# A change to a kernel

A Trainium2 kernel in raw Bass. Each change is traced through the code before it is run; then its result is given, and at the end why.

## The kernel

This version passes the check below. Parts that the changes do not touch are left out, as marked.

~~~python
from contextlib import ExitStack
import concourse.bass as bass
from concourse import mybir
F32 = mybir.dt.float32
F32R = mybir.dt.float32r
I32 = mybir.dt.int32
BF16 = mybir.dt.bfloat16
ALU = mybir.AluOpType
ACT = mybir.ActivationFunctionType
AX = mybir.AxisListType
P = 128
D = 256
KT = D // P
H, HD = 16, 16
WIN = 64
GT = 256
TPG = GT // P
BPG = GT // WIN
HPT = P // HD
QH = HPT // 2
E = 8
# ... lines 22 to 24 left out
K = 2
ZR = D + 2
def expert_tiles(T):
    return -(-((K * T + E * (P - 1)) // P) // 8) * 8
# ... lines 29 to 35 stand in the diff
def layer(nc, x, wqkvo, wgate, bias, wffn, identity, consts, out):
    T = x.shape[0]
    NT = T // P
    NG = T // GT
    GPB = 1024 // GT
    XC = 8
    NS = wffn.shape[1] - E
    NTS = expert_tiles(T)
    REGION = T + P
    GA = 5
    NU = 3
    NW = E + NS
    at, NCONST = constants(T)
    with ExitStack() as ctx:
        def sb(name, shape, dt=F32):
            return ctx.enter_context(nc.sbuf_tensor(name, shape, dt))
        def sem(name):
            return ctx.enter_context(nc.semaphore(name))
        def f(ap):
            return ap.bitcast(F32)
# ... lines 56 to 59 left out
        wF = [sb(f"wF{a}", [P, E + NS, 6 * P], F32R) for a in range(2)]
# ... lines 61 to 64 left out
        probs = sb("probs", [P, 2, KT * HPT * WIN])
# ... lines 66 to 83 left out
        identf = sb("identf", [P, P])
# ... lines 85 to 87 left out
        onesf = sb("onesf", [P, P])
        logits = sb("logits", [P, NT, E])
# ... lines 90 to 92 left out
        before = sb("before", [P, P], BF16)
# ... lines 94 to 100 left out
        picked = sb("picked", [P, K + 1, TPG, E])
        slots = sb("slots", [P, TPG, E])
        slot = sb("slot", [P, GPB, K, TPG], I32)
        fill = sb("fill", [P, ZR])
        fill_at = sb("fill_at", [P, E], I32)
        counts = sb("counts", [P, 4, E])
# ... lines 107 to 113 stand in the diff
        ps = ctx.enter_context(nc.psum_tensor("ps", [P, 8, 512], F32))
        S = [ps[:, 2 * i:2 * i + 2, :] for i in range(2)]
        yo = vm[:, :, :, :, :].rearrange("p a t h d -> p (a t h d)").rearrange("p (b c) -> p b c", b=8)
        vtflat = vt[:, :, :, :, :].rearrange("p a t h d -> p (a t h d)")
        hf = vtflat[:, 0:NU * GT].rearrange("p (a c) -> p a c", a=NU)
        sg = vtflat[:, NU * GT:2 * NU * GT].rearrange("p (a c) -> p a c", a=NU)
        h1 = vtflat[:, 1536:1536 + 4 * P].rearrange("p (a b c) -> p a b c", a=2, b=2)
        ya = [flat[:, c:c + K * TPG * D].rearrange("p (t j d) -> p j t d", j=K, t=TPG) for flat, n in (
            (bd[:, :, :, :, :, :].rearrange("p a m n h q -> p (a m n h q)"), 4),
            (z[:, :, :, :].rearrange("p g t c -> p (g t c)"), 2), (wraw, 2))
# ... lines 124 to 130 stand in the diff
        few = probs[:, 1, 704:704 + E * NT].rearrange("p (e k) -> p e k", e=E)
        def const(name):
            return cst[:, at[name][0]:at[name][0] + at[name][1]]
# ... lines 134 to 137 left out
        zt_order = [g % 2 for g in range(GA)] + [(g - GA) % 5 for g in range(GA, NG)]
        zt_of = [(zt_places[n], s_zt[n], 16 * (zt_order[:g].count(n) + 1)) for g, n in enumerate(zt_order)]
        PV, RT, BANK_A, BANK_B = 4, 5, 6, 7
# ... lines 141 to 173 left out
        s_oTh, s_oTl = sem("oT_hi"), sem("oT_lo")
        s_wo, s_x2 = sem("attention_out_in_psum"), sem("x2_ready")
        s_zTp, s_zTh, s_zTl = sem("zT_in_psum"), sem("zT_hi"), sem("zT_lo")
        s_lgp, s_lg = sem("logits_in_psum"), sem("logits_ready")
        s_zst = sem("zT_stored")
        s_tok = sem("tokens_numbered")
# ... lines 180 to 185 stand in the diff
        s_T, s_zh, s_zl = sem("rows_transposed"), sem("rows_hi"), sem("rows_lo")
        s_g1, s_s1, s_h1 = sem("tile_gate_up"), sem("tile_silu"), sem("tile_hidden")
        s_hT, s_hTh, s_hTl = sem("hidden_transposed"), sem("hiddenT_hi"), sem("hiddenT_lo")
        s_d1, s_y1, s_ds = sem("tile_out"), sem("tile_scaled"), sem("tile_places")
        s_ya = [sem(f"expert_rows_{i}") for i in range(NY)]
        s_yy, s_cb = sem("expert_rows_together"), sem("expert_rows_added")
        s_wG = sem("router_weights_split")
        s_esc = sem("router_scores")
# ... lines 194 to 200 stand in the diff
        zT_dram = nc.dram_tensor("zT_scratch", (NG, P, 2 * KT * GT), F32, kind="Internal").ap()
        def wait_apart(eng, s, value):
# ... lines 203 to 206 left out
        def after(eng, s, value):
            if not isinstance(value, int) or value > 0:
                eng.wait_ge(s, value)
# ... lines 210 to 216 left out
        def sweep_tiles(eng, tile, begin=None):
# ... lines 218 to 224 left out
        def later(q, m, d):
            return 8 * q + m + d, q + (m + d) // 8, (m + d) % 8
        XPC = NT // XC
        with nc.Block() as block:
            @block.sync
            def _(eng):
# ... lines 231 to 233 left out
                eng.dma_start(identf[:, :], identity).then_inc(s_id, 16)
# ... lines 235 to 246 left out
                def load_weights(w):
                    after(eng, s_wFl, 2 * (w - 1))
# ... lines 249 to 254 stand in the diff
                        eng.dma_start(shift[32 * part:P:64, pb, :].rearrange("m (a c) -> m a c", c=32),
                                      negs[32 * part:32 * part + 32, pb, :]).then_inc(s_mr[pb], 16)
                def store_zt(G):
                    eng.wait_ge(s_zTl, G + 1)
                    eng.wait_ge(s_zTh, G + 1)
                    dst = zT_dram[G] if isinstance(G, int) else zT_dram[bass.ds(G, 1), :, :].rearrange("o p c -> p (o c)")
# ... lines 261 to 272 left out
                def epilogue():
                    eng.wait_ge(s_S, BPG * NG)
                    eng.wait_ge(s_zst, 32)
                    for g in range(2):
                        eng.dma_start(f(zt_of[g][0]), zT_dram[g].rearrange("p (a k c) -> p a k c", a=2, k=KT)
                                      ).then_inc(zt_of[g][1], 16)
# ... lines 279 to 286 left out
                for e in range(E):
                    row = eng.snap(fill_regs[e], min_val=0, max_val=E * REGION - P)
                    eng.dma_start(z_slots[bass.ds(row, P), :], fill[:, :]).then_inc(s_fill, 16)
                eng.dma_start(z_slots[E * REGION:E * REGION + P, :], fill[:, :]).then_inc(s_fill, 16)
                eng.wait_ge(s_fill, 16 * (E + 1))
                for c in range(GPB):
                    eng.wait_ge(s_sc[c], 64 * NG // GPB)
# ... lines 294 to 320 left out
            def _(eng):
                count = [0]
                def chain(ins):
                    count[0] += 1
                    ins.then_inc(s_pool, 1)
                    eng.wait_ge(s_pool, count[0])
# ... lines 327 to 351 left out
                chain(eng.tensor_copy(before[:, :], const("before")))
# ... lines 353 to 419 left out
            def _(eng):
                def product(out, lhsT, rhs, start, stop, skip=False):
                    for n, (a, b) in enumerate(((0, 0), (0, 1), (1, 0))):
                        mm = eng.matmul(out, lhsT(a), rhs(b), start=start and n == 0,
                                        stop=stop and n == 2, skip_group_check=skip)
                    return mm
                def bank(n):
                    return ps[:, n, :].rearrange("p (a c) -> p a c", a=2)
                def transposes(src, out_bank, s_done):
                    for k in range(KT):
                        for t in range(TPG):
                            mm = eng.transpose(bank(out_bank)[:, k, t * P:(t + 1) * P],
# ... lines 432 to 436 left out
                def q_of(G, chunks=range(KT), ks=range(KT)):
                    if 0 in chunks and 0 in ks:
                        eng.wait_ge(s_yTl, G + 1)
                    for m in chunks:
                        for k in ks:
                            mm = product(bank(BANK_A)[:, m, :], lambda a: wA[:, a, 0, k, m * P:(m + 1) * P],
# ... lines 443 to 445 left out
                def k_of(G, chunks=range(KT), ks=range(KT), to=BANK_A):
                    if 0 in chunks and 0 in ks and to == BANK_A:
                        eng.wait_ge(s_qs, G + 1)
                    for m in chunks:
                        for k in ks:
                            mm = product(bank(to)[:, m, :], lambda a: wA[:, a, 1, k, m * P:(m + 1) * P],
# ... lines 452 to 455 left out
                def v_of(G, tiles=range(TPG), ks=range(KT), read=s_k):
                    if 0 in tiles and 0 in ks:
                        eng.wait_ge(read, G + 1)
                    for t in tiles:
                        for k in ks:
                            mm = product(bank(BANK_A)[:, t, :], lambda a: yT[:, a, k, t * P:(t + 1) * P],
# ... lines 462 to 464 left out
                def scores_of(b, par, n, mask):
# ... lines 466 to 470 left out
                    for m in range(KT):
                        for c in range(2):
                            mm = eng.matmul(S[n % 2][:, c, m * QH * WIN:(m + 1) * QH * WIN],
# ... lines 474 to 482 left out
                def shift_of(b, g, n):
                    eng.wait_ge(s_mr[n % 2], 32 * (2 * g + n // 2 + 1))
                    for c in range(2):
                        mm = eng.matmul(S[n % 2][:, c, :], onesb[64 * c:64 * c + 64, :], shift[64 * c:64 * c + 64, n % 2, :],
                                        start=False, stop=True, skip_group_check=True)
                    mm.then_inc(s_M, 1)
                def pv_of(b, par, n, wait):
# ... lines 490 to 493 left out
                    for r in range(2 * KT):
                        for i in range(4):
                            h = HPT * (r % 2) + 4 * (r // 2) + i
                            mm = eng.matmul(pv[32 * i:32 * i + 32, r, :], v[:, par, n // 2, h, :],
                                            probs[:, n % 2, h * WIN:(h + 1) * WIN], start=True, stop=True)
                    mm.then_inc(s_pv, 1)
                def pvT_of(b):
                    eng.wait_ge(s_pvc, b + 1)
                    for c in range(KT):
                        mm = eng.transpose(ps[:, PV, (KT + c) * P:(KT + c + 1) * P], pvs[:, c * P:(c + 1) * P],
                                           identf[:, :])
                    mm.then_inc(s_pvT, 1)
                def oT_of(b):
                    eng.wait_ge(s_o, b + 1)
                    eng.transpose(o_T, o[:, :], identf[:, :]).then_inc(s_oTp, 1)
                def wo_of(G, tiles=range(TPG)):
# ... lines 510 to 512 left out
                    for t in tiles:
                        for c in range(2):
                            mm = product(bank(BANK_B)[:, t, :], lambda a: oT[:, a, c, 2 * t:2 * t + 2, :].rearrange("p b q -> p (b q)"),
                                         lambda b: wA[:, b, 3, c, :], c == 0, c == 1)
                        mm.then_inc(s_wo, 1)
                def zT_of(G, c):
                    eng.wait_ge(s_x2, TPG * (G + 1))
                    eng.wait_ge(s_yz[1], TPG * (G + 1))
                    after(eng, s_lg, G)
                    transposes(z[:, c], BANK_B, s_zTp)
                def logits_of(G, tiles=range(TPG)):
                    if 0 in tiles:
                        eng.wait_ge(s_zTl, G + 1)
                    for t in tiles:
                        for k in range(KT):
                            for a in range(2):
                                mm = eng.matmul(ps[:, BANK_B, 16 * t:16 * t + 16], zT[:, a, k, t * P:(t + 1) * P],
                                                wG[:, a, k, :, :].rearrange("p a e -> p (a e)"),
                                                start=(k == 0 and a == 0), stop=(k == KT - 1 and a == 1))
                    if TPG - 1 in tiles:
                        mm.then_inc(s_lgp, 1)
                def places_of(G):
                    eng.wait_ge(s_rk, 8 * (G + 1))
                    after(eng, s_ix, G)
                    one = [sel[:, bass.ds(TPG * G + t, 1), :].rearrange("p o e -> p (o e)") for t in range(TPG)]
                    out = [ps[:, RT, 256 + E * t:256 + E * (t + 1)] for t in range(TPG)]
                    eng.matmul(out[0], before[:, :], one[0], start=True, stop=False)
                    eng.matmul(out[0], onesb[:, :], seen[:, :], start=False, stop=True)
                    eng.matmul(out[1], before[:, :], one[1], start=True, stop=False)
                    eng.matmul(out[1], onesb[:, :], one[0], start=False, stop=False)
                    eng.matmul(out[1], onesb[:, :], seen[:, :], start=False, stop=True).then_inc(s_cum, 1)
                def step(g, turn, place, par, old, ahead):
                    for n in range(BPG):
                        b = BPG * g + n
                        n2, par2 = (n + 1) % BPG, par if n < BPG - 1 else 1 - par
                        if ahead or n < BPG - 1:
# ... lines 549 to 554 left out
                            first = n == BPG - 1 and place == GPB - 1
# ... lines 556 to 598 left out
                def prologue():
# ... lines 600 to 614 left out
                    scores_of(0, 0, 0, mask_first)
                    eng.wait_ge(s_v, 1)
# ... lines 617 to 685 stand in the diff
                    eng.wait_ge(s_zin[m], 16 * (q + 1))
                    after(eng, s_zl, t - 1)
# ... lines 688 to 695 stand in the diff
                        mm = product(ps[:, m % 2, 0:2 * P], lambda a: z1[:, m % 2, a, k * P:(k + 1) * P],
                                     lambda b: weights(e, b, 2 * k * P, 2 * (k + 1) * P), k == 0, k == KT - 1)
                    mm.then_inc(s_g1, 1)
                def hidden_T(t, q, m):
                    eng.wait_ge(s_h1, t + 1)
                    if isinstance(t, int) and t == 1:
# ... lines 702 to 709 stand in the diff
                    after(eng, s_y1, t - 1)
                    product(ps[:, 2 + m % 2, 0:D], lambda a: hT[:, m % 2, a, :],
                            lambda b: weights(e, b, 4 * P, 6 * P), True, True).then_inc(s_d1, 1)
                def tile(q, m, first, last):
# ... lines 714 to 735 stand in the diff
                    if i + 2 < NS * NG:
                        gate_up(i + 2)
                    down(i)
            @block.scalar
            def _(eng):
                def flat(ap):
                    return ap.rearrange("p a k c -> p (a k c)")
                def hi_of(dst, src_bank, s_in, s_out, G):
                    eng.wait_ge(s_in, G + 1)
                    eng.copy(dst, ps[:, src_bank, :].rearrange("p (a c) -> p a c", a=2)).then_inc(s_out, 1)
                def v_copy(G, par, parts=(0, 1, 2, 3)):
# ... lines 747 to 752 left out
                    if 1 in parts:
                        eng.copy(vm[64:P, par, :, :, 0:HD], src[0:64])
                        eng.copy(vm[0:64, par, 1, :, 0:HD], src[64:P, 0])
                        eng.copy(vm[0:64, 1 - par, 0, :, 0:HD], src[64:P, 1]).then_inc(s_v, 1)
                def q_copy(G):
                    eng.wait_ge(s_qp, G + 1)
                    eng.copy(qs[:, :], ps[:, BANK_A, :]).then_inc(s_qs, 1)
# ... lines 760 to 767 left out
                def k_copy(G, par, at=BANK_A):
                    eng.wait_ge(s_kp, G + 1)
                    eng.copy(kT[:, par, :, 1:BPG + 1, :].rearrange("p k b c -> p k (b c)"),
                             ps[:, at, :].rearrange("p (a c) -> p a c", a=2)).then_inc(s_k, 1)
# ... lines 772 to 777 left out
                def pv_copy(b):
                    eng.wait_ge(s_pv, b + 1)
                    eng.copy(pvs[:, :], pv.rearrange("p r q -> p (r q)")).then_inc(s_pvc, 1)
# ... lines 781 to 787 left out
                def step(g, turn, place, par, old, ahead):
                    for n in range(BPG):
# ... lines 790 to 804 left out
                        if n == 3 and 2 <= g < NW + 2:
                            w = g - 2
                            eng.wait_ge(s_wf[w % 2], 16 * (w // 2 + 1))
                            eng.copy(wF[0][:, weights_at(w), :], wraw_of[:, w % 2, :]).then_inc(s_wFh, 1)
# ... lines 809 to 816 left out
                        if n == 1 and ahead:
                            q_by_heads(g + 1, 1 - par, (3,))
                            eng.wait_ge(s_k, g + 1)
                            eng.copy(kT[:, 1 - par, :, 0, :], kT[:, par, :, BPG, :]).then_inc(s_halo, 1)
                        if n == 2 and ahead:
                            v_copy(g + 1, 1 - par, (1, 2, 3))
                def prologue():
# ... lines 824 to 834 left out
                    k_copy(0, 0, BANK_B)
                    q_by_heads(0, 0, (0, 1), 1)
# ... lines 837 to 879 stand in the diff
                    after(eng, s_g1, t - 1)
                    eng.copy(z1[:, m % 2, 0, :], ps[:, 4 + m % 2, 0:D]).then_inc(s_zh, 1)
# ... lines 882 to 885 left out
                for n in range(2, 5):
                    g = GA + n
                    eng.dma_start(f(zt_of[g][0]), zT_dram[g].rearrange("p (a k c) -> p a k c", a=2, k=KT)
                                  ).then_inc(zt_of[g][1], 16)
                def silu(t, q, m):
                    eng.wait_ge(s_g1, t + 1)
                    after(eng, s_h1, t - 1)
                    eng.activation(h1[:, m % 2, 0, :], ps[:, m % 2, 0:P], ACT.Silu).then_inc(s_s1, 1)
                def hidden_hi(t, q, m):
                    eng.wait_ge(s_hT, t + 1)
                    after(eng, s_d1, t - 1)
                    eng.copy(hT[:, m % 2, 0, :], ps[:, 6 + m % 2, 0:P]).then_inc(s_hTh, 1)
                def scaled(t, q, m):
# ... lines 899 to 901 left out
                    eng.activation(yo[:, m, :], ps[:, 2 + m % 2, 0:D], ACT.Copy, scale=w).then_inc(s_y1, 1)
                def tile(q, m, first, last):
                    if not (last and m >= 6):
                        rows_hi(*later(q, m, 2))
                    if not (last and m == 7):
                        silu(*later(q, m, 1))
                    hidden_hi(*later(q, m, 0))
                    if not (first and m == 0):
                        scaled(*later(q, m, -1))
                silu(0, 0, 0)
# ... lines 912 to 923 stand in the diff
                    eng.wait_ge(s_in, G + 1)
                    eng.tensor_tensor(dst, ps[:, src_bank, :].rearrange("p (a c) -> p a c", a=2), f(hi),
                                      ALU.subtract).then_inc(s_out, 1)
                def statistics(which, G):
                    for t in range(TPG):
                        eng.bn_stats(stats[:, which, t, :], xs[:, bass.ds(TPG * G + t, 1), :].rearrange("p o d -> p (o d)")
# ... lines 930 to 933 left out
                def normalise(which, G, c=0):
                    eng.wait_ge(s_rs[which], G + 1)
                    for t in range(TPG):
                        eng.tensor_scalar((y, z[:, c])[which][:, t, 0:D],
                                          xs[:, bass.ds(TPG * G + t, 1), :].rearrange("p o d -> p (o d)"),
                                          mv[:, which, t, 0:1], rstd[:, which, t:t + 1], ALU.subtract, ALU.mult
                                          ).then_inc(s_yz[which], 1)
                    if which == 1:
                        eng.tensor_copy(z[:, c, :, D], cst[:, bass.ds(TPG * G, TPG)]).then_inc(s_tok, 1)
# ... lines 943 to 946 left out
                def neg_max(b, n):
# ... lines 948 to 953 left out
                    eng.tensor_tensor(negs[32:64, n % 2, :], negm[:, n % 2, :], negs[0:32, n % 2, :],
                                      ALU.subtract).then_inc(s_nl, 1)
                def o_of(b):
# ... lines 957 to 959 left out
                    eng.tensor_tensor(o[:, :].rearrange("p (h d) -> p h d", h=HPT), pvT[:, :, 0:HD],
                                      rden[:, :].unsqueeze(2).to_broadcast([P, HPT, HD]), ALU.mult).then_inc(s_o, 1)
                def oT_lo(b, n):
                    eng.wait_ge(s_oTh, b + 1)
                    eng.tensor_tensor(oT[:, 1, :, n, :], o_T.rearrange("p (c q) -> p c q", c=2), f(oT[:, 0, :, n, :]),
                                      ALU.subtract).then_inc(s_oTl, 1)
                def residual(G):
                    eng.wait_ge(s_wo, TPG * (G + 1))
                    for t in range(TPG):
                        xt = xs[:, TPG * G + t, :]
                        eng.tensor_tensor(xt, xt, ps[:, BANK_B, t * D:(t + 1) * D], ALU.add).then_inc(s_x2, 1)
# ... lines 971 to 994 left out
                def ranks(G):
                    link(eng.tensor_tensor(cmp_gt[:, :, :, :], cmp_gt[:, :, :, :], cmp_eq[:, :, :, :], ALU.add), 8 * G + 5)
                    link(eng.tensor_reduce(rank[:, :, :], cmp_gt[:, :, :, :], AX.X, ALU.add), 8 * G + 6)
                    after(eng, s_ix, G - 1)
                    eng.tensor_scalar(sel[:, bass.ds(TPG * G, TPG), :], rank[:, :, :], 1.0 * K, None,
                                      ALU.is_lt).then_inc(s_rk, 1)
                    eng.tensor_tensor(chosen[:, G % 2, :, :, :], rank[:, :, :].unsqueeze(1).to_broadcast([P, K, TPG, E]),
                                      const("choice").unsqueeze(2).unsqueeze(3).to_broadcast([P, K, TPG, E]),
                                      ALU.is_equal).then_inc(s_rk, 1)
# ... lines 1004 to 1057 left out
                def prologue():
# ... lines 1059 to 1065 left out
                    def weights_lo(w):
                        eng.wait_ge(s_wA, w + 1)
                        eng.tensor_tensor(wA[:, 1, w, :, :].rearrange("p k c -> p (k c)"), wraw[:, w * 512:(w + 1) * 512],
                                          f(wA[:, 0, w, :, :]).rearrange("p k c -> p (k c)"), ALU.subtract).then_inc(s_wAl, 1)
# ... lines 1070 to 1077 left out
                    for h in range(2, QH):
                        eng.tensor_scalar(bd[:, 0, :, :, h, :], qs[:, :].rearrange("p (m n q) -> p m n q", m=KT, n=BPG),
                                          const("quad")[:, h:h + 1], None, ALU.mult).then_inc(s_bd2, 1)
# ... lines 1081 to 1089 left out
                    eng.tensor_copy(wG[:, 0, :, 0, :], graw[:, :, :]).then_inc(s_wG, 1)
                    eng.tensor_copy(wG[:, 1, :, 0, :], graw[:, :, :]).then_inc(s_wG, 1)
                    eng.wait_ge(s_wG, 3)
# ... lines 1093 to 1117 stand in the diff
                    chain(eng.tensor_copy(tokens, ps[:, RT, 288:288 + E]))
                    eng.tensor_tensor(fill_at[:, :], tokens, const("region"), ALU.add).then_inc(s_fo, 1)
                    chain(eng.tensor_tensor(few, tokens.unsqueeze(2).to_broadcast([P, E, NT]),
                                           const("tile_rows").unsqueeze(1).to_broadcast([P, E, NT]), ALU.is_gt))
                    chain(eng.tensor_reduce(tiles, few, AX.X, ALU.add))
                    chain(eng.tensor_tensor(few[:, :, 0:E], tiles.unsqueeze(1).to_broadcast([P, E, E]),
# ... lines 1124 to 1142 stand in the diff
                    chain(eng.tensor_tensor(esc, esc, sel[:, :, :], ALU.mult))
                    chain(eng.tensor_reduce(token_sum, esc, AX.X, ALU.add))
                def weight_sums():
                    chain(eng.tensor_scalar(token_sum, token_sum, 1e-8, None, ALU.add))
                    chain(eng.reciprocal(token_sum, token_sum))
                    chain(eng.tensor_tensor(esc, esc, token_sum.unsqueeze(2).to_broadcast([P, NT, E]), ALU.mult))
                    eng.tensor_reduce(wsum, esc.rearrange("p t e -> p e t"), AX.X, ALU.add).then_inc(s_cs, 1)
                def mean_weights():
                    eng.wait_ge(s_tot, 1)
# ... lines 1152 to 1211 stand in the diff
                    eng.tensor_tensor(z1[:, m % 2, 1, :], ps[:, 4 + m % 2, 0:D], f(z1[:, m % 2, 0, :]),
                                      ALU.subtract).then_inc(s_zl, 1)
                def hidden(t, q, m):
                    eng.wait_ge(s_s1, t + 1)
                    after(eng, s_hT, t - 1)
                    eng.tensor_tensor(h1[:, m % 2, 1, :], h1[:, m % 2, 0, :], ps[:, m % 2, P:2 * P], ALU.mult).then_inc(s_h1, 1)
                def hidden_lo(t, q, m):
                    eng.wait_ge(s_hTh, t + 1)
                    eng.tensor_tensor(hT[:, m % 2, 1, :], ps[:, 6 + m % 2, 0:P], f(hT[:, m % 2, 0, :]),
                                      ALU.subtract).then_inc(s_hTl, 1)
                def destinations(t, q, m):
                    eng.wait_ge(s_zin[m], 16 * (q + 1))
                    after(eng, s_ysc[m], 16 * q)
                    eng.tensor_scalar(dest[:, m:m + 1], zin[:, m, D + 1:D + 2], tile_e[:, t:t + 1], zin[:, m, D:D + 1],
                                      ALU.not_equal, ALU.add).then_inc(s_ds, 1)
                def tile(q, m, first, last):
# ... lines 1228 to 1232 left out
                    destinations(*later(q, m, 0))
                rows_lo(0, 0, 0)
                rows_lo(1, 0, 1)
                accumulate(GA - 1)
                hidden(0, 0, 0)
                sweep_tiles(eng, tile)
                def combined(g):
                    eng.wait_ge(s_yy, g + 1)
# ... lines 1241 to 1258 stand in the diff
    from concourse import mybir as my
    from concourse.bass_utils import run_bass_kernel_spmd
    def transposed(w):
        return w.T.reshape(KT, P, w.shape[0]).transpose(1, 0, 2)
# ... lines 1263 to 1268 left out
    def expert(gate, up, down):
# ... lines 1270 to 1275 left out
    T = x.shape[0] * x.shape[1]
    e, p = np.arange(E), np.arange(P)
    values = {
        "token": K * (p[:, None] + P * np.arange(T // P)),
        "before": p[:, None] < p,
        "region": e * (T + P),
        "expert": e,
        "lower": (e[:, None] > e).reshape(-1),
        "upto": (e[:, None] >= e).reshape(-1),
        "tile_rows": P * np.arange(T // P),
# ... lines 1286 to 1291 stand in the diff
    for name, (c, w) in at.items():
        consts[:, c:c + w] = values[name]
    arrays = {
# ... lines 1295 to 1298 left out
        "wffn": np.stack(ffn, 1),
# ... lines 1300 to 1309 left out
~~~

## The check

Each version is built for the chip and then run in the instruction-level simulator with its race detector on. The run must end, and the outputs must be finite and agree with the reference within bounds. A version can fail by a data race, a semaphore race, a deadlock, NaN or inf, wrong values, a read of memory that it has not written, or a refusal by the build. The simulator fills memory that was never written with NaN and refuses most reads of bytes that still belong to an earlier tile.

## Change 1, to the kernel above

~~~diff
--- before.py
+++ after.py
@@ -29,7 +29,7 @@
 def constants(T):
     at, c = {}, 0
     for name, n in (("token", T // P), ("before", P), ("region", E), ("expert", E), ("lower", E * E),
-                    ("upto", E * E), ("tile_rows", T // P), ("tile", expert_tiles(T)), ("choice", K), ("quad", HPT // 2)):
+                    ("upto", E * E), ("tile_rows", T // P), ("tile", expert_tiles(T)), ("choice", K), ("quad", HPT // 2), ("index", 1)):
         at[name] = (c, n)
         c += n
     return at, c
@@ -107,7 +107,7 @@
         tile_e, tile_w = sb("tile_e", [P, NTS]), sb("tile_w", [P, NTS])
         tile_ei, tile_row = sb("tile_ei", [P, NTS + 2], I32), sb("tile_row", [P, NTS], I32)
         dest = sb("dest", [P, 8], I32)
-        hh = sb("hh", [P, NU, 2, GT], F32R)
+        wD = sb("wD", [P, NS, 2 * P])
         wAflat = wA[:, :, :, :, :].rearrange("p a w k c -> p (a w k c)")
         z1 = wAflat[:, 0:2 * 2 * D].rearrange("p (b a c) -> p b a c", b=2, a=2)
         hT = wAflat[:, 2048:2048 + 2 * 2 * P].rearrange("p (b a c) -> p b a c", b=2, a=2)
@@ -124,7 +124,9 @@
             for c in range(0, n * K * TPG * D, K * TPG * D)]
         NY = len(ya)
         zin = z[:, :, :, :].rearrange("p g t c -> p (g t) c")
-        table = [probs[:, i, 0:NTS * E].rearrange("p (t e) -> p t e", e=E) for i in range(2)]
+        fit, fit_tiles = probs[:, 0, 0:E], probs[:, 0, E:2 * E]
+        e_col, start_col, off_col, row_col, w_col = (probs[:, 0, 16 + i:17 + i] for i in range(5))
+        diag = [probs[:, 0, 64 + NTS * i:64 + NTS * (i + 1)] for i in range(3)]
         esc = probs[:, 0, 640:640 + NT * E].rearrange("p (t e) -> p t e", e=E)
         token_sum = probs[:, 0, 896:896 + NT]
         wsum = probs[:, 1, 640:640 + E]
@@ -180,6 +182,8 @@
         s_pl = sem("places_step")
         s_rk, s_cum, s_sl, s_ix, s_sc = (sem("ranking_step"), sem("places_in_psum"), sem("places_copied"),
                                          sem("slots_ready"), [sem(f"rows_scattered_{i}") for i in range(GPB)])
+        s_dg, s_tb, s_dw, s_wb = (sem("table_columns"), sem("table_in_psum"), sem("weight_column"), sem("tile_weights_in_psum"))
+        s_wD = sem("shared_down_weights_loaded")
         s_cnt, s_fo, s_fill, s_tab, s_tw = (sem("counts_in_psum"), sem("fill_places"), sem("tiles_filled"),
                                             sem("tile_table"), sem("tile_weights"))
         s_zin, s_ysc = [sem(f"rows_loaded_{i}") for i in range(8)], [sem(f"rows_out_{i}") for i in range(8)]
@@ -194,7 +198,7 @@
         s_rt, s_cs, s_tot = sem("routing_step"), sem("column_sums"), sem("totals_in_psum")
         s_wFh, s_wFl = sem("expert_weights_hi"), sem("expert_weights_lo")
         s_gu, s_sg = sem("gate_up_in_psum"), sem("silu_ready")
-        s_hf, s_hh, s_hl = sem("hidden_ready"), sem("hidden_hi"), sem("hidden_lo")
+        s_hf = sem("hidden_ready")
         s_yd, s_acc, s_out = sem("ffn_out_in_psum"), sem("rows_accumulated"), sem("out_stored")
         z_slots = nc.dram_tensor("z_slots", (E * REGION + P, ZR), F32, kind="Internal").ap()
         y_rows = nc.dram_tensor("y_rows", (K * T, D), F32, kind="Internal").ap()
@@ -249,6 +253,7 @@
                     eng.dma_start(wraw_of[:, w % 2, :], wffn[:, weights_at(w), :]).then_inc(s_wf[w % 2], 16)
                 load_weights(0)
                 load_weights(1)
+                eng.dma_start(wD[:, :, :], wffn[:, E:E + NS, 4 * P:6 * P]).then_inc(s_wD, 16)
                 def load_mrow(b, pb):
                     for part, ready in enumerate((s_nh, s_nl)):
                         eng.wait_ge(ready, b + 1)
@@ -617,69 +622,77 @@
                     yT_of(1)
                     maxima_T(0, None)
                     eng.wait_ge(s_setup, 1)
-                def gate_up(i):
+                def gate_up(i, halves=range(2)):
                     g, e = i // NS, i % NS
                     if e == 0:
                         eng.wait_ge(zt_of[g][1], zt_of[g][2])
                     after(eng, s_hf, i - 2)
-                    for c in range(2):
+                    for c in halves:
                         for k in range(KT):
                             mm = product(bank(unit_banks[i % NU])[:, c, :],
                                          lambda a: wF[a][:, E + e, (2 * k + c) * P:(2 * k + c + 1) * P],
                                          lambda b: zt_of[g][0][:, b, k, :], k == 0, k == KT - 1)
-                    mm.then_inc(s_gu, 1)
+                    if 1 in halves:
+                        mm.then_inc(s_gu, 1)
                 def down(i):
                     g, e = i // NS, i % NS
-                    eng.wait_ge(s_hl, i + 1)
+                    eng.wait_ge(s_hf, i + 1)
                     if e == 0:
                         after(eng, s_acc, g - 1)
                     for t in range(TPG):
-                        mm = product(bank(2 + (g + GA) % 2)[:, t, :], lambda a: hh[:, i % NU, a, t * P:(t + 1) * P],
-                                     lambda b: wF[b][:, E + e, 4 * P:6 * P], e == 0 and t == 0, e == NS - 1, True)
+                        mm = eng.matmul(bank(2 + (g + GA) % 2)[:, t, :], hf[:, i % NU, t * P:(t + 1) * P], wD[:, e, :],
+                                        start=e == 0 and t == 0, stop=e == NS - 1, skip_group_check=True)
                     mm.then_inc(s_yd, 1)
                 def epilogue():
                     pv_of(BPG * NG - 1, 1, BPG - 1, True)
+                    pvT_of(BPG * NG - 1)
                     logits_of(NG - 2)
-                    pvT_of(BPG * NG - 1)
+                    oT_of(BPG * NG - 1)
                     eng.wait_ge(s_wFl, 2 * NW)
-                    gate_up(0)
-                    oT_of(BPG * NG - 1)
-                    gate_up(1)
+                    eng.wait_ge(s_wD, 16)
+                    gate_up(0, (0,))
                     eng.wait_ge(s_lg, NG - 1)
                     wo_of(NG - 1)
+                    gate_up(0, (1,))
+                    gate_up(1)
+                    places_of(NG - 2)
                     gate_up(2)
-                    places_of(NG - 2)
+                    zT_of(NG - 1, GPB - 1)
                     down(0)
-                    gate_up(3)
+                    gate_up(3, (0,))
+                    logits_of(NG - 1)
+                    gate_up(3, (1,))
                     down(1)
-                    zT_of(NG - 1, GPB - 1)
                     gate_up(4)
-                    down(2)
-                    logits_of(NG - 1)
-                    gate_up(5)
-                    down(3)
                     eng.wait_ge(s_rk, 8 * NG)
                     eng.wait_ge(s_ix, NG - 1)
                     for n, column in enumerate((sel[:, NT - 2, :], sel[:, NT - 1, :], seen[:, :])):
                         mm = eng.matmul(ps[:, RT, 288:288 + E], onesb[:, :], column, start=n == 0, stop=n == 2)
                     mm.then_inc(s_cnt, 1)
                     places_of(NG - 1)
+                    down(2)
+                    gate_up(5)
+                    eng.wait_ge(s_dg, 1)
+                    eng.matmul(ps[:, BANK_B, 64:64 + 2 * NTS], onesf[:, :], probs[:, 0, 64:64 + 2 * NTS],
+                               start=True, stop=True).then_inc(s_tb, 1)
+                    down(3)
                     gate_up(6)
                     down(4)
                     gate_up(7)
+                    eng.wait_ge(s_cs, 1)
+                    eng.matmul(ps[:, BANK_B, 0:E], onesf[:, :], wsum, start=True, stop=True).then_inc(s_tot, 1)
                     down(5)
                     gate_up(8)
+                    eng.wait_ge(s_dw, 1)
+                    eng.matmul(ps[:, BANK_B, 256:256 + NTS], onesf[:, :], diag[2], start=True, stop=True).then_inc(s_wb, 1)
                     down(6)
                     gate_up(9)
-                    down(7)
-                    eng.wait_ge(s_cs, 1)
-                    eng.matmul(ps[:, BANK_B, 0:E], onesf[:, :], wsum, start=True, stop=True).then_inc(s_tot, 1)
-                    down(8)
-                    down(9)
+                    for i in range(7, NS * GA):
+                        down(i)
                 sweep(eng, step, prologue, epilogue)
-                expert_regs = [eng.alloc_register(f"expert_{m}") for m in range(8)]
-                def experts_of(first, half):
-                    eng.load(expert_regs[4 * half:4 * half + 4], tile_ei[0:1, bass.ds(first, 4)])
+                expert_regs = [eng.alloc_register(f"expert_{m}") for m in range(16)]
+                def experts_of(q):
+                    eng.load(expert_regs[8 * (q % 2):8 * (q % 2) + 8], tile_ei[0:1, bass.ds(8 * q, 8)])
                 def weights(e, a, c0, c1):
                     return wF[a][:, bass.ds(e, 1), c0:c1].rearrange("p o c -> p (o c)")
                 def rows_T(t, q, m):
@@ -688,8 +701,8 @@
                     for k in range(KT):
                         mm = eng.transpose(ps[:, 4 + m % 2, k * P:(k + 1) * P], zin[:, m, k * P:(k + 1) * P], identf[:, :])
                     mm.then_inc(s_T, 1)
-                def tile_gate_up(t, q, m, reg):
-                    e = eng.snap(expert_regs[reg % 8], min_val=0, max_val=E - 1)
+                def tile_gate_up(t, q, m):
+                    e = eng.snap(expert_regs[t % 16], min_val=0, max_val=E - 1)
                     eng.wait_ge(s_zl, t + 1)
                     after(eng, s_h1, t - 1)
                     for k in range(KT):
@@ -702,8 +715,8 @@
                         eng.wait_ge(s_tw, 1)
                     after(eng, s_hTl, t - 1)
                     eng.transpose(ps[:, 6 + m % 2, 0:P], h1[:, m % 2, 1, :], identf[:, :]).then_inc(s_hT, 1)
-                def tile_down(t, q, m, reg):
-                    e = eng.snap(expert_regs[reg % 8], min_val=0, max_val=E - 1)
+                def tile_down(t, q, m):
+                    e = eng.snap(expert_regs[t % 16], min_val=0, max_val=E - 1)
                     eng.wait_ge(s_hTl, t + 1)
                     if t < 2:
                         eng.wait_ge(s_acc, GA - 1 + t)
@@ -714,22 +727,20 @@
                     if not (last and m >= 6):
                         rows_T(*later(q, m, 2))
                     if not (last and m == 7):
-                        tile_gate_up(*later(q, m, 1), m + 1)
-                    if m == 1:
-                        experts_of(8 * q + 4, 1)
-                    if m == 5 and not last:
-                        experts_of(8 * q + 8, 0)
+                        tile_gate_up(*later(q, m, 1))
+                    if m == 1 and not last:
+                        experts_of(q + 1)
                     hidden_T(*later(q, m, 0))
                     if not (first and m == 0):
-                        tile_down(*later(q, m, -1), m + 7)
+                        tile_down(*later(q, m, -1))
                 rows_T(0, 0, 0)
                 rows_T(1, 0, 1)
-                experts_of(0, 0)
-                tile_gate_up(0, 0, 0, 0)
+                experts_of(0)
+                tile_gate_up(0, 0, 0)
                 sweep_tiles(eng, tile)
                 eng.wait_ge(s_h1, NTS)
                 gate_up(NS * GA)
-                tile_down(NTS - 1, NTS // 8 - 1, 7, 7)
+                tile_down(NTS - 1, NTS // 8 - 1, 7)
                 eng.wait_ge(s_y1, NTS)
                 gate_up(NS * GA + 1)
                 for i in range(NS * GA, NS * NG):
@@ -837,43 +848,30 @@
                     weights_hi(3)
                     v_copy(0, 0)
                     hi_of(yT[:, 0, :, :], BANK_A, s_yTp, s_yTh, 1)
+                def load_zt(i):
+                    g = i // NS
+                    for n in [n for n in range(g + 1, NG) if zt_order[n] == zt_order[g]][:1]:
+                        eng.dma_start(f(zt_of[n][0]), zT_dram[n].rearrange("p (a k c) -> p a k c", a=2, k=KT)
+                                      ).then_inc(zt_of[n][1], 16)
                 def silu_of(i):
                     eng.wait_ge(s_gu, i + 1)
                     after(eng, s_hf, i - 2)
                     eng.activation(sg[:, i % NU, :], ps[:, unit_banks[i % NU], 0:GT], ACT.Silu).then_inc(s_sg, 1)
-                def hidden_hi_of(i):
-                    eng.wait_ge(s_hf, i + 1)
-                    after(eng, s_yd, i - 2)
-                    eng.copy(hh[:, i % NU, 0, :], hf[:, i % NU, :]).then_inc(s_hh, 1)
-                    g = i // NS
                     if i % NS == NS - 1:
-                        later_groups = [n for n in range(g + 1, NG) if zt_order[n] == zt_order[g]][:1]
-                        for n in later_groups:
-                            eng.dma_start(f(zt_of[n][0]), zT_dram[n].rearrange("p (a k c) -> p a k c", a=2, k=KT)
-                                          ).then_inc(zt_of[n][1], 16)
+                        load_zt(i)
                 def epilogue():
                     zT_hi(NG - 2, True)
                     pv_copy(BPG * NG - 1)
                     oT_hi(BPG * NG - 1, BPG - 1)
-                    silu_of(0)
-                    silu_of(1)
-                    silu_of(2)
-                    hidden_hi_of(0)
-                    silu_of(3)
-                    hidden_hi_of(1)
+                    for i in range(3):
+                        silu_of(i)
                     zT_hi(NG - 1, True)
-                    silu_of(4)
-                    hidden_hi_of(2)
-                    silu_of(5)
-                    hidden_hi_of(3)
-                    for i in range(4, NS * GA - 2):
-                        silu_of(i + 2)
-                        hidden_hi_of(i)
-                        if i == 4:
-                            eng.wait_ge(s_rk, 8 * NG)
-                            eng.activation(esc, logits[:, :, :], ACT.Sigmoid).then_inc(s_esc, 1)
-                    hidden_hi_of(NS * GA - 2)
-                    hidden_hi_of(NS * GA - 1)
+                    for i in range(3, 5):
+                        silu_of(i)
+                    eng.wait_ge(s_rk, 8 * NG)
+                    eng.activation(esc, logits[:, :, :], ACT.Sigmoid).then_inc(s_esc, 1)
+                    for i in range(5, NS * GA):
+                        silu_of(i)
                 sweep(eng, step, prologue, epilogue)
                 def rows_hi(t, q, m):
                     eng.wait_ge(s_T, t + 1)
@@ -912,12 +910,8 @@
                 eng.wait_ge(s_tw, 1)
                 sweep_tiles(eng, tile)
                 scaled(NTS - 1, NTS // 8 - 1, 7)
-                silu_of(NS * GA)
-                silu_of(NS * GA + 1)
                 for i in range(NS * GA, NS * NG):
-                    if i + 2 < NS * NG:
-                        silu_of(i + 2)
-                    hidden_hi_of(i)
+                    silu_of(i)
             @block.vector
             def _(eng):
                 def lo_of(dst, hi, src_bank, s_in, s_out, G):
@@ -1093,25 +1087,19 @@
                     eng.tensor_tensor(wG[:, 0, :, 1, :], graw[:, :, :], f(wG[:, 0, :, 0, :]), ALU.subtract).then_inc(s_wG, 1)
                 def hidden_of(i):
                     eng.wait_ge(s_sg, i + 1)
-                    after(eng, s_hl, i - 2)
+                    after(eng, s_yd, i - 2)
                     u = i % NU
                     eng.tensor_tensor(hf[:, u, :], sg[:, u, :], ps[:, unit_banks[u], GT:2 * GT], ALU.mult).then_inc(s_hf, 1)
                 def accumulate(g):
                     eng.wait_ge(s_yd, NS * (g + 1))
                     xg = xs[:, TPG * g:TPG * (g + 1), :].rearrange("p t d -> p (t d)")
                     eng.tensor_tensor(xg, xg, ps[:, 2 + (g + GA) % 2, :], ALU.add).then_inc(s_acc, 1)
-                def hidden_lo_of(i):
-                    u = i % NU
-                    eng.wait_ge(s_hh, i + 1)
-                    eng.tensor_tensor(hh[:, u, 1, :], hf[:, u, :], f(hh[:, u, 0, :]), ALU.subtract).then_inc(s_hl, 1)
                 count = [0]
                 def chain(ins):
                     count[0] += 1
                     ins.then_inc(s_rt, 1)
                     eng.wait_ge(s_rt, count[0])
                 tokens, tiles, tiles_end, mean_w = (counts[:, i, :] for i in range(4))
-                def over_tiles(ap):
-                    return ap.unsqueeze(1).to_broadcast([P, NTS, E])
                 def count_tiles():
                     eng.wait_ge(s_cnt, 1)
                     eng.wait_ge(s_pv, BPG * NG)
@@ -1124,19 +1112,20 @@
                                            const("upto").rearrange("p (e f) -> p e f", e=E), ALU.mult))
                     chain(eng.tensor_reduce(tiles_end, few[:, :, 0:E], AX.X, ALU.add))
                 def tile_table():
-                    chain(eng.tensor_tensor(table[0], const("tile").unsqueeze(2).to_broadcast([P, NTS, E]),
-                                           over_tiles(tiles_end), ALU.is_ge))
-                    chain(eng.tensor_reduce(tile_e[:, :], table[0], AX.X, ALU.add))
-                    chain(eng.tensor_tensor(table[0], table[0], over_tiles(tiles), ALU.mult))
-                    chain(eng.tensor_reduce(tile_w[:, :], table[0], AX.X, ALU.add))
+                    chain(eng.tensor_scalar(fit, tiles_end, const("index"), None, ALU.is_le))
+                    chain(eng.tensor_reduce(e_col, fit, AX.X, ALU.add))
+                    chain(eng.tensor_tensor(fit_tiles, fit, tiles, ALU.mult))
+                    chain(eng.tensor_reduce(start_col, fit_tiles, AX.X, ALU.add))
+                    chain(eng.tensor_scalar(off_col, start_col, const("index"), -1.0 * P, ALU.subtract, ALU.mult))
+                    chain(eng.tensor_scalar(row_col, e_col, 1.0 * REGION, off_col, ALU.mult, ALU.add))
+                    eng.tensor_scalar(diag[0], identf[:, 0:NTS], e_col, None, ALU.mult)
+                    eng.tensor_scalar(diag[1], identf[:, 0:NTS], row_col, None, ALU.mult).then_inc(s_dg, 1)
                 def tile_places():
-                    chain(eng.tensor_tensor(tile_w[:, :], const("tile"), tile_w[:, :], ALU.subtract))
-                    chain(eng.tensor_scalar(table[0][:, :, 0], tile_e[:, :], 1.0 * REGION, None, ALU.mult))
-                    chain(eng.tensor_scalar(tile_w[:, :], tile_w[:, :], 1.0 * P, None, ALU.mult))
-                    chain(eng.tensor_tensor(tile_w[:, :], tile_w[:, :], table[0][:, :, 0], ALU.add))
                     chain(eng.memset(tile_ei[:, :], 0))
-                    chain(eng.tensor_scalar(tile_ei[:, 0:NTS], tile_e[:, :], 1.0 * (E - 1), None, ALU.min))
-                    chain(eng.tensor_scalar(tile_row[:, :], tile_w[:, :], 1.0 * E * REGION, None, ALU.min))
+                    eng.wait_ge(s_tb, 1)
+                    chain(eng.tensor_scalar(tile_row[:, :], ps[:, BANK_B, 64 + NTS:64 + 2 * NTS], 1.0 * E * REGION, None, ALU.min))
+                    chain(eng.tensor_scalar(tile_ei[:, 0:NTS], ps[:, BANK_B, 64:64 + NTS], 1.0 * (E - 1), None, ALU.min))
+                    chain(eng.tensor_copy(tile_e[:, :], ps[:, BANK_B, 64:64 + NTS]))
                     eng.memset(h1[:, 0, 0, 0:1], 0.0).then_inc(s_tab, 1)
                 def token_weights():
                     eng.wait_ge(s_esc, 1)
@@ -1152,60 +1141,54 @@
                     chain(eng.tensor_scalar(mean_w, tokens, 1.0, None, ALU.max))
                     chain(eng.reciprocal(mean_w, mean_w))
                     chain(eng.tensor_tensor(mean_w, mean_w, ps[:, BANK_B, 0:E], ALU.mult))
+                def weight_column():
+                    chain(eng.tensor_scalar(fit, const("expert"), e_col, None, ALU.is_equal))
+                    chain(eng.tensor_tensor(fit, fit, mean_w, ALU.mult))
+                    chain(eng.tensor_reduce(w_col, fit, AX.X, ALU.add))
+                    eng.tensor_scalar(diag[2], identf[:, 0:NTS], w_col, None, ALU.mult).then_inc(s_dw, 1)
                 def tile_weights():
-                    chain(eng.tensor_tensor(table[1], tile_e[:, :].unsqueeze(2).to_broadcast([P, NTS, E]),
-                                           over_tiles(const("expert")), ALU.is_equal))
-                    chain(eng.tensor_tensor(table[1], table[1], over_tiles(mean_w), ALU.mult))
-                    eng.tensor_reduce(tile_w[:, :], table[1], AX.X, ALU.add).then_inc(s_tw, 1)
+                    eng.wait_ge(s_wb, 1)
+                    eng.tensor_copy(tile_w[:, :], ps[:, BANK_B, 256:256 + NTS]).then_inc(s_tw, 1)
                 def epilogue():
                     def zT_lo(G):
                         lo_of(zT[:, 1, :, :], zT[:, 0, :, :], BANK_B, s_zTh, s_zTl, G)
                     zT_lo(NG - 2)
                     o_of(BPG * NG - 1)
                     logits_add(NG - 2)
+                    oT_lo(BPG * NG - 1, BPG - 1)
                     comparisons(NG - 2)
-                    oT_lo(BPG * NG - 1, BPG - 1)
-                    ranks(NG - 2)
                     residual(NG - 1)
                     statistics(1, NG - 1)
+                    ranks(NG - 2)
+                    hidden_of(0)
+                    normalise(1, NG - 1, 3)
+                    hidden_of(1)
                     places_copy(NG - 2)
-                    hidden_of(0)
-                    hidden_of(1)
-                    hidden_lo_of(0)
-                    normalise(1, NG - 1, 3)
+                    zT_lo(NG - 1)
                     hidden_of(2)
-                    hidden_lo_of(1)
-                    hidden_lo_of(2)
-                    accumulate(0)
-                    zT_lo(NG - 1)
-                    hidden_of(3)
-                    hidden_lo_of(3)
                     logits_add(NG - 1)
                     comparisons(NG - 1)
                     ranks(NG - 1)
-                    hidden_of(4)
-                    hidden_lo_of(4)
+                    accumulate(0)
                     places_copy(NG - 1)
                     count_tiles()
+                    hidden_of(3)
+                    tile_table()
+                    hidden_of(4)
+                    tile_places()
+                    hidden_of(5)
                     accumulate(1)
-                    hidden_of(5)
-                    hidden_lo_of(5)
-                    tile_table()
-                    hidden_of(6)
-                    hidden_lo_of(6)
-                    tile_places()
-                    accumulate(2)
-                    hidden_of(7)
-                    hidden_lo_of(7)
                     token_weights()
                     weight_sums()
+                    hidden_of(6)
+                    accumulate(2)
+                    mean_weights()
+                    weight_column()
+                    hidden_of(7)
                     hidden_of(8)
-                    hidden_lo_of(8)
                     accumulate(3)
-                    mean_weights()
+                    tile_weights()
                     hidden_of(9)
-                    hidden_lo_of(9)
-                    tile_weights()
                 sweep(eng, step, prologue, epilogue)
                 def rows_lo(t, q, m):
                     eng.wait_ge(s_zh, t + 1)
@@ -1241,18 +1224,17 @@
                     eng.wait_ge(s_acc, max(g, GA - 1) + 1)
                     eng.tensor_tensor(xs[:, TPG * g:TPG * (g + 1), :], xs[:, TPG * g:TPG * (g + 1), :],
                                       ya[g % NY][:, 0, :, :], ALU.add).then_inc(s_cb, 1)
-                for i in range(NG):
-                    for e in range(NS):
-                        if i < NG - GA:
-                            hidden_of(NS * (GA + i) + e)
-                            if e == 0 and i:
-                                combined(i - 1)
-                            hidden_lo_of(NS * (GA + i) + e)
-                    if 0 < i <= NG - GA:
-                        accumulate(GA + i - 1)
-                    if i >= NG - GA:
-                        combined(i - 1)
-                combined(NG - 1)
+                turns = {5 * g // 4 + 3: g for g in range(NG)}
+                for n in range(NS * (NG - GA)):
+                    hidden_of(NS * GA + n)
+                    if n % 2 and n > 1:
+                        accumulate(GA + (n - 3) // 2)
+                    if n in turns:
+                        combined(turns[n])
+                accumulate(NG - 1)
+                for g in range(NG):
+                    if 5 * g // 4 + 3 >= NS * (NG - GA):
+                        combined(g)
 def kernel(**inputs):
     import numpy as np
     import concourse.bacc as bacc
@@ -1286,6 +1268,7 @@
         "tile": np.arange(expert_tiles(T)),
         "choice": np.arange(K),
         "quad": p[:, None] // HD % QH == np.arange(QH),
+        "index": p[:, None],
     }
     at, n = constants(T)
     consts = np.zeros((P, n), np.float32)
~~~

### Trace

1. Hunks in order.
- `constants` and `values`: one column more, `index` = p.
- Allocations: `hh` [P,3,2,256] goes; `wD` [P,NS,256] F32 arrives.
- `table` is replaced by `fit`, `fit_tiles`, five columns and three `diag` blocks in `probs[:, 0]`.
- Semaphores: `s_dg`, `s_tb`, `s_dw`, `s_wb`, `s_wD` added; `s_hh`, `s_hl` removed.
- Sync: loads `wD`.
- Tensor: half `gate_up`, single-pass `down`, reordered epilogue, three ones-matmuls (one old, two new) into BANK_B, 16 expert registers.
- Scalar: `hidden_hi_of` removed; its reload moves into `silu_of`.
- Vector: `hidden_lo_of` removed, new table arithmetic, new epilogue order, new final loop over `turns`.

2. Sizes. `down(0)` to `down(9)` are the NS * GA units, so NS = 2. `hh` took 6144 bytes per partition and `wD` takes 2048, so space falls.
- In `probs`, `esc` starts at 640 and `token_sum` at 896: 256 columns, which is NT * E at NT = 32. More would overlap.
- The scalar loads `g = GA + n` for n up to 4 and so reads `zT_dram[9]`: NG is at least 10.
- GPB = 1024/256 = 4, and `s_sc` expects 64 * NG // GPB, so whole 1024-token blocks are meant: NG is 12 or 16. The exact fit points to T = 4096, NT = 32, NG = 16. The line that fixes T is not printed.
- NTS = ceil((8192 + 1016)/128) = 72, already a multiple of 8.

3. Is `down` legal with plain operands? `h1`, in the same `vtflat` as `hf`, is transposed against F32 `identf`, and `hf` was subtracted without `f()`, so `hf` is F32 like `wD`. The `start` falls on e = 0, t = 0 only. It clears the bank's written bits, t = 1 then overwrites, and e = 1 accumulates, as the Trainium skill describes for a first matmul that clears the whole bank. `eng.wait_ge(s_wD, 16)` covers the load. Legal and correct.

4. With `hh` gone, is `hf` protected? Slot i % 3 was last read by `down(i-3)`, and `after(eng, s_yd, i - 2)` demands exactly that many downs: `hidden_of(3)` needs 1, `hidden_of(9)` needs 7. The read side waits `s_hf` i + 1. Closed.

5. Reload of zt. `silu_of(1)` waits `s_gu` 2, after which `gate_up(0)` and `gate_up(1)` have completed, since the Trainium skill gives matmuls completion in program order. Only then is place 0 refilled with group 2. The repeated wait in `gate_up(0, (1,))` comes before `s_gu` can reach 2, so no second increment can meet it. How the store of each group orders with these reads is in lines left out.

6. Table values. `fit` is tiles_end <= p, the old comparison with p as tile number. `off_col` = (start - p) * -128 and `row_col` = e * REGION + off, the old formulas. `diag[0]` and `diag[1]` fill 64..136 and 136..208, and `diag[2]` ends at 280, below `esc` at 640. A product with ones puts each diagonal value on all partitions; 72 is within 128. Assuming `onesf` holds ones, as its use for `wsum` requires, the values hold. `probs` is free because `count_tiles` waits `s_pv`.

7. BANK_B order. The table matmul follows the tensor wait `s_rk` 8 * NG, issued on the vector after `logits_add(NG-1)`. `s_tot` is written after `s_cs`, which follows `tile_places`. The weight matmul follows `s_dw`, after `mean_weights` has read columns 0..8. `hidden_T` at t = 1 waits `s_tw`. No collision is found.

8. Epilogue progress. `residual(NG-1)` needs only `wo_of`, which follows half of `gate_up(0)`. `logits_add(NG-1)` needs `down(0)` and `gate_up(3, (0,))`, both satisfied by `hidden_of(0)`. `tile_places` needs `s_tb`, preceded by `down(2)` with `s_hf` 3 and `gate_up(5)` with `s_hf` 3: met. `accumulate(3)` needs `down(7)` with `s_hf` 8, already issued. One thing remains open: `normalise(1, NG-1, 3)` now precedes `places_copy(NG-2)`. Whether the producer of `s_rs` is queued behind work that needs those places is in lines left out.

9. Registers. `expert_regs[t % 16]` needs a Python integer t. The unchanged `if t < 2:` followed by a wait at `GA - 1 + t` makes sense only with integers. At q, m = 1 the other half is reloaded; its last user, `tile_down` of 8q - 1, ran at m = 0. The last load reads 64..72 of 74. Sound.

10. Final vector loop at NG = 16: n runs 0..21. `accumulate(GA + (n - 3) // 2)` runs at n = 3 (group 5), 5 (6), ..., 17 (12), 19 (13), 21 (14); group 15 follows the loop. The turns 5 * g // 4 + 3 are: g = 0 at 3, 4 at 8, 8 at 13, 12 at 18, 13 at 19, 14 at 20, 15 at 21.

11. Does each `combined(g)` find its count? It waits `eng.wait_ge(s_acc, max(g, GA - 1) + 1)`.
- n = 3: `s_acc` is 6, need 5.
- n = 13: 11, need 9.
- n = 18: `accumulate(12)` has run, 13, need 13.
- n = 19: 14, need 14.
- n = 20, g = 14: still 14, need 15. The only printed increment of `s_acc` is `accumulate`, on this same vector queue, and `accumulate(14)` stands behind this wait, at n = 21.

The vector queue therefore waits for its own later instruction. `combined(15)` at n = 21 would likewise need 16 before `accumulate(15)`. The removed loop called `accumulate` before each matching `combined`.

12. Could the trailing loop save it? It takes only g with 5 * g // 4 + 3 >= 22, and g = 15 gives 21, so it is empty at NG = 16. At NG = 12 the loop has 14 steps and takes only g up to 8, with the rest after `accumulate(NG - 1)`; at that size this loop would not stall. The exact `probs` fit favours 16.

13. Weighing. Arithmetic, slots and banks hold on the printed lines. The stall at n = 20 is independent of schedule once NG = 16, and the run should stop with the vector engine waiting on `s_acc` 15. The order around `normalise` is only an unseen possibility, of the same kind. The forecast is a deadlock.

Verdict before the run: it deadlocks (chance of passing: 7 in 100).

### Result

The version deadlocked.

~~~text
DeadlockException: Deadlock detected!
simulate(): machine quiescent with 14 timeline(s) still parked — deadlock:
  Core 0: DVE waits for an instruction of its own.
  Core 0: DVE is stuck at I-14555 (TensorTensor, kernel.py:1225): rows_accumulated (Sem244) is 14 and must be >= 15. DVE I-14560 (TensorTensor, kernel.py:1096) would add 1, but comes 3 instructions after this wait, on the same engine; 1 more instruction would add to it.
  Core 0: ACT is stuck at I-14572 (EventSemaphore, just after kernel.py:859): barrier_Pool_Activation_PE_DVE_SP_release (Sem97) is 0 and must be >= 1. PL I-14581 (EventSemaphore) would add 4, but comes 1 instruction after I-14580, where PL is stuck.
  Core 0: PL is stuck at I-14580 (EventSemaphore, just after kernel.py:423): barrier_Pool_Activation_PE_DVE_SP_gather (Sem96) is 1 and must be >= 4. SP I-14577 (Drain, just after kernel.py:323) would add 1, but comes 3 instructions after I-1157, where SP is stuck; 2 more instructions would add to it.
  Core 0: SP is stuck at I-1157 (DMACopy, kernel.py:323): expert_rows_added (Sem232) is 14 and must be >= 15. DVE I-14555 (TensorTensor, kernel.py:1225) would add 1, but DVE is stuck at it; 1 more instruction would add to it.
  Core 0: PE is stuck at I-10083 (Matmult, kernel.py:643): hidden_
~~~

## Trying a fix

Step 11 found this fault: DVE I-14555, line 1225, is `combined(14)`, whose `rows_accumulated` wait of 15 meets 14, while I-14560, line 1096, is `accumulate(14)` behind it. `combined(15)` has the same slip. Both must follow `accumulate(NG - 1)`. The PE entry is cut.

~~~diff
--- before.py
+++ after.py
@@ -1225,5 +1225,5 @@
                     eng.tensor_tensor(xs[:, TPG * g:TPG * (g + 1), :], xs[:, TPG * g:TPG * (g + 1), :],
                                       ya[g % NY][:, 0, :, :], ALU.add).then_inc(s_cb, 1)
-                turns = {5 * g // 4 + 3: g for g in range(NG)}
+                turns = {5 * g // 4 + 3: g for g in range(NG - 2)}
                 for n in range(NS * (NG - GA)):
                     hidden_of(NS * GA + n)
@@ -1234,5 +1234,5 @@
                 accumulate(NG - 1)
                 for g in range(NG):
-                    if 5 * g // 4 + 3 >= NS * (NG - GA):
+                    if g >= NG - 2 or 5 * g // 4 + 3 >= NS * (NG - GA):
                         combined(g)
 def kernel(**inputs):
~~~

At NG = 16, `turns` ends with g = 13, whose wait for 14 is met at n = 19. Step n = 21 then gives 15 and `accumulate(15)` gives 16 before `combined(14)` and `combined(15)`. `down(31)` needs only `hidden_of(31)`, no longer blocked. Each group is still combined once, in order, so `s_cb` reaches 16. No space or semaphore is added. The remaining risk is a race or wrong value that the stall hid. Chance of passing: 88 in 100.

The patched version passed the check.

The run confirms that the stall is gone and that no further fault shows; the patched version was not run on a chip. The patch cures the fault. "Both must follow `accumulate(NG - 1)`" is too strong for `combined(14)`: it needs only `accumulate(14)`, so it could stand after that call at n = 21. The patch gives up that earlier place, ahead of `accumulate(15)`.

## Why change 1 failed

The deciding rule comes from the code and from the Trainium skill's PSUM page: the VectorE queue is strict FIFO, so a wait cannot be met by an instruction queued behind it on the same engine. Before the change, each `accumulate(GA + i - 1)` was issued before the `combined` that needed its group. A chip would hang too (not run).

The trace in hindsight. Step 11 decided it, on step 10's list of turns. Recounted, one detail is false: step 2 says the division gives ceil(9208/128) = 72, already a multiple of 8, but `expert_tiles` floors that quotient to 71 and then rounds it up to a multiple of 8; NTS = 72 itself is right, so nothing that rests on it changes. NG = 16, inferred in step 2 while the line fixing T was not printed, is settled by the message: two accumulates remain at the stall, groups 14 and 15. Step 8's open doubt about `normalise` rested on left-out lines; the failing run got past the epilogue to the final loop, so no stall occurred there. The second stall named in step 11, `combined(15)` at n = 21, is absent from the patched version. The table arithmetic, banks and registers of steps 6, 7 and 9 pass the check in the patched version.

To carry over. When a change interleaves two series on one in-order engine by separate formulas, compare each consumer's turn with its producer's turn through the last trips, where the faster schedule can overtake the slower.
